# A change to a kernel

A Trainium2 kernel in raw Bass. Each change is traced through the code before it is run; then its result is given, and at the end why.

## The inputs

From the reference program:

~~~python
kernel_name = 'mk_cond_seq_d2_seqx_r8_b96f96'
~~~

The reference program's inputs, by name, type and shape:

~~~text
x: float32 [2, 512, 144]
cond_1152: float32 [2, 144]
L0_cond_ln1_w: float32 [144]
L0_cond_ln1_b: float32 [144]
L0_cond_wq: float32 [144, 144]
L0_cond_wk: float32 [144, 144]
L0_cond_wv: float32 [144, 144]
L0_cond_wo: float32 [144, 144]
L0_cond_wo_b: float32 [144]
L0_cond_ln2_w: float32 [144]
L0_cond_ln2_b: float32 [144]
L0_cond_fc1_w: float32 [144, 576]
L0_cond_fc1_b: float32 [576]
L0_cond_fc2_w: float32 [576, 144]
L0_cond_fc2_b: float32 [144]
L0_cond_ada_w: float32 [144, 864]
L0_cond_ada_b: float32 [864]
L1_cond_w_adaln: float32 [144, 864]
L1_cond_b_adaln: float32 [864]
L1_cond_w_qkv: float32 [144, 432]
L1_cond_b_qkv: float32 [432]
L1_cond_w_proj: float32 [144, 144]
L1_cond_b_proj: float32 [144]
L1_cond_w_gate: float32 [144, 4]
L1_cond_w1: float32 [4, 144, 576]
L1_cond_b1: float32 [4, 576]
L1_cond_w2: float32 [4, 576, 144]
L1_cond_b2: float32 [4, 144]
~~~

## The kernel

This version passes the check below. Parts that the changes do not touch are left out, as marked.

~~~python
import concourse.bass as bass
from concourse import mybir
from contextlib import ExitStack
fp32 = mybir.dt.float32
bf16 = mybir.dt.bfloat16
ALU = mybir.AluOpType
ACT = mybir.ActivationFunctionType
AX = mybir.AxisListType
P = 128
B, S, D = 2, 512, 144
T = S // P
C = B * T
NH, HD = 16, 9
G4 = 4
NHG = NH // G4
NPAIR = B * NH // 2
DT = D - P
NPART = 6
TR_ = NPART * DT
TB_ = TR_ + 3
HID = 4 * D
E = 4
NM0 = -(-HID // P)
NM1 = E * HID // P
PW = 64
MXC = NPART * HD
NN = 2 * D + 2 * TR_
NG = 4 * D
NA = 4 * NN + NG
EPS = (1e-5, 1e-6)
Q_PART = ((0, 1, 2), (3, 4), (5,))
K_PART = ((0, 3, 5), (1, 4), (2,))
def two_blocks(nc, x, cond_t, consts, ada, rows, wqkv, w_tails, wo, w1, we_tails, w2, out):
    ctx = ExitStack()
    with ctx:
        def sb(name, shape, dt=fp32):
            return ctx.enter_context(nc.sbuf_tensor(name, shape, dt))
        def sem(name):
            return ctx.enter_context(nc.semaphore(name))
        A_PROB, A_KT, A_QT, A_QK = 0, 16384, 16384 + 8192, 16384 + 8192 + 4096
        arena = sb("arena", [P, A_QK + 8192])
        def f32(off, n):
            return arena[:, off:off + n]
        def b16(off, n):
            return arena[:, off:off + n].bitcast(bf16)
        prob = f32(A_PROB, 16384).rearrange("p (u h c q) -> p u h c q", u=2, h=G4, c=T)
        kT = b16(A_KT, 8192).rearrange("p (b h s) -> p b h s", b=B, h=NH)
        qT = b16(A_QT, 4096).rearrange("p (b r s) -> p b r s", b=B, r=NH // 2)
        qk = b16(A_QK, 8192).rearrange("p (k b t h c) -> p k b t h c", k=2, b=B, t=T, h=NH)
# ... lines 50 to 76 left out
        NW = 2 * 3 * D + HID + E
        w_src = f32(A_QT, NW)
        NS = NW - 3 * D
        w_a = b16(A_QT + NW, NS // 2)
        w_b = f32(A_QT + NW + NS // 2, NS)
        w_c = b16(A_QT + NW + NS // 2 + NS, NS // 2)
        assert NW + 2 * NS <= 4096
        NE = E * HID
# ... lines 85 to 94 left out
        X = sb("X", [P, C, D])
        qkv = sb("qkv", [P, C, 3 * D])
        o_tok = sb("o_tok", [P, C, D])
        wq_m = sb("wq_m", [P, 2, 3 * D])
        w_tail = sb("w_tail", [P, NW], bf16)
        we_tail = sb("we_tail", [P, NE], bf16)
        w1d = sb("w1d", [P, HID])
        wog_m = sb("wog_m", [P, B, 2, D])
        wog_t = sb("wog_t", [DT, B, 2, D])
        w2g = sb("w2g", [P, B, NM0, D])
        gbias = sb("gbias", [P, B, 3, D])
        graw = we_tail[:, :].bitcast(fp32)[:, 0:3 * B * D].rearrange("p (s b d) -> p s b d", s=3, b=B)
        g_last = sb("g_last", [P, B, D])
        NC_ = (P, 4, 4, 4, NM0 + NM1, E)
        cst = sb("cst", [P, sum(NC_)])
        idf, cm, ct, pick, b1c, gate_m = [cst[:, sum(NC_[:n]):sum(NC_[:n + 1])] for n in range(6)]
# ... lines 111 to 126 left out
        spl = sb("spl", [P, 2, T, G4 * HD])
# ... lines 128 to 136 left out
        ps = ctx.enter_context(nc.psum_tensor("ps", [P, 8, 512], fp32))
        psb = [ps[:, n, :].bitcast(bf16) for n in range(8)]
        TRB, PVB = 7, 6
        NAMES = """x_in0 x_in1 cond_in consts_in ada1_in adat_in adag_in adar_in gb_in wo_in w2d_in wq_in wt_in
        wt2_in w1d_in et_in one_v ones_h
        we_in out_done id_b silu_a silu_v mod_mm mod_v cb_v gate_mm gates_v gated kt_zero qk_pad vs_pad
        wt_v et_v half_set ln_stats ln_aggr ln_ve ln_y ln_z ln_zt ln_ht ln_r
        qkv_mm qkv_ev xb o_tr oT_ev oTt_ev proj_mm x_new fc1_mm gelu fc2_mm lg_mm route ln_tail gates_a bias2 moe_mm
        moe_acc fin""".split()
        s = {n: sem(n) for n in NAMES}
        AT = """st ex sm mx nstep tq tk evq evk pv oev ot on vs spv spa spp qz""".split()
        a = [{n: sem(f"{n}{l}") for n in AT} for l in range(2)]
        block = ctx.enter_context(nc.Block())
        def pos(i, k):
            q, r = divmod(k, 4)
            hg = i + q
            return min(max(hg, 0), NHG - 1) if isinstance(i, int) else hg, r // 2, r % 2
        LOOP0, LOOPN = 4, 8
        def halves(eng, half):
            for h in range(-3, LOOP0):
                half(0, h, True)
            with eng.Fori(0, LOOPN // 4) as i:
                for k in range(LOOP0, LOOP0 + 4):
                    half(i, k, False)
            for h in range(LOOP0 + LOOPN, NPAIR + 4):
                half(0, h, True)
        def has(i, k, peeled, lo=0):
            return not peeled or lo <= 4 * i + k < NPAIR
        @block.sync
        def _(sp):
            sp.dma_start(X[:, 0:T, :], x[0:S, :].rearrange("(c p) d -> p c d", p=P)).then_inc(s["x_in0"], 16)
            sp.dma_start(ada_m[:, 0:NN], ada[0:P, 0:NN]).then_inc(s["ada1_in"], 16)
            sp.dma_start(ada_t[0:DT + 1, :], ada[P:D + 1, :]).then_inc(s["adat_in"], 16)
            sp.dma_start(cst[:, :], consts).then_inc(s["consts_in"], 16)
            sp.dma_start(X[:, T:C, :], x[S:B * S, :].rearrange("(c p) d -> p c d", p=P)).then_inc(s["x_in1"], 16)
            sp.dma_start(w_src[0:TB_, 0:3 * D], w_tails[:, 0:3 * D]).then_inc(s["wt_in"], 16)
            sp.dma_start(ada_m[:, NN:NN + NG], ada[0:P, NN:NN + NG]).then_inc(s["adag_in"], 16)
            sp.dma_start(wq_m[:, :, :], wqkv.rearrange("l p f -> p l f")).then_inc(s["wq_in"], 16)
            sp.dma_start(ada_m[:, NN + NG:NA], ada[0:P, NN + NG:NA]).then_inc(s["adar_in"], 16)
            sp.dma_start(w_src[0:TB_, 3 * D:NW], w_tails[:, 3 * D:NW]).then_inc(s["wt2_in"], 16)
            sp.dma_start(w1d[:, :], w1[0:P, 0:HID]).then_inc(s["w1d_in"], 16)
            sp.dma_start(w2g[:, 1, 0:NM0 - 1, :], w2[0:(NM0 - 1) * P, :].rearrange("(m p) d -> p m d", p=P)).then_inc(s["w2d_in"], 16)
            sp.dma_start(w2g[0:64, 1, NM0 - 1, :], w2[(NM0 - 1) * P:HID, :]).then_inc(s["w2d_in"], 16)
            sp.wait_ge(a[0]["on"], 16)
            sp.dma_start(e_src[0:TR_, :], we_tails).then_inc(s["et_in"], 16)
            sp.wait_ge(a[1]["tq"], NPAIR)
            sp.dma_start(w1e, w1[0:P, HID:HID + NE]).then_inc(s["we_in"], 16)
            sp.dma_start(w2e, w2[HID:HID + NE, :].rearrange("(m p) d -> p m d", p=P)).then_inc(s["we_in"], 16)
            sp.dma_start(b2_row.rearrange("p e d -> p (e d)"), rows[:, 3 * D:7 * D].partition_broadcast(P)).then_inc(s["we_in"], 16)
            for c in range(C):
                sp.wait_ge(s["fin"], 2 * (c + 1))
                sp.dma_start(out[c * P:(c + 1) * P, :], X[:, c, :]).then_inc(s["out_done"], 16)
            sp.wait_ge(s["out_done"], 16 * C)
        def split_pool(pool, l, hg, b):
            for kq, where in ((0, Q_PART), (1, K_PART)):
                v = qkv[:, b * T:(b + 1) * T, bass.ds(kq * D + hg * (G4 * HD), G4 * HD)]
                v4 = v.rearrange("p t (h d) -> p t h d", h=G4)
                r = spg[:, kq]
                r4 = r.rearrange("p t (h d) -> p t h d", h=G4)
                def put(g):
                    return qk[:, kq, b, :, bass.ds(hg * G4, G4), g * HD:(g + 1) * HD]
                yield v4, r4, put, where
        @block.gpsimd
        def _(pool):
            def rstd(n, b):
                pool.wait_ge(s["ln_ve"], 2 * n + b + 1)
                pool.tensor_tensor(ln4[:, 1, b, :], ln4[:, 0, b, :], minus_half[:, :], ALU.pow).then_inc(s["ln_y"], 1)
# ... lines 204 to 206 left out
            pool.memset(vS[:, :, :, :, 0:1], 1.0).then_inc(s["vs_pad"], 1)
            pool.memset(qk.rearrange("p k b t h c -> p (k b t h) c")[:, :, MXC:PW], 0.0).then_inc(s["qk_pad"], 1)
            pool.wait_ge(s["qk_pad"], 1)
            pool.memset(qk[:, 1].rearrange("p b t h c -> p (b t h) c")[:, :, MXC:MXC + 3], 1.0).then_inc(s["qk_pad"], 1)
            pool.wait_ge(s["half_set"], 1)
            rstd(0, 0)
            rstd(0, 1)
            pool.dma_start(wog_m[:, 1], wo[:, 0:P, :].rearrange("l p f -> p l f")).then_inc(s["wo_in"], 16)
            pool.dma_start(wog_t[:, 1], wo[:, P:D, :].rearrange("l p f -> p l f")).then_inc(s["wo_in"], 16)
            pool.dma_start(gbias[:, 1].rearrange("p n d -> p (n d)"), rows[:, 0:3 * D].partition_broadcast(P)).then_inc(s["gb_in"], 16)
            kz = kT.rearrange("p b (r two) s -> p (b r) two s", two=2)
            pool.wait_ge(s["ln_y"], 2)
            pool.memset(kz[64:128, :, 0, :].bitcast(fp32), 0.0).then_inc(s["kt_zero"], 1)
            pool.wait_ge(s["kt_zero"], 1)
            pool.memset(kz[0:64, :, 1, :].bitcast(fp32), 0.0).then_inc(s["kt_zero"], 1)
            pool.wait_ge(s["kt_zero"], 2)
            def fold_gates():
                pool.wait_ge(s["gates_a"], 3)
                pool.wait_ge(s["wo_in"], 32)
                pool.wait_ge(s["gb_in"], 16)
                for b in range(B):
                    for l in range(2):
                        pool.tensor_tensor(wog_m[:, b, l, :], wog_m[:, 1, l, :], graw[:, 2 * l, b, :], ALU.mult).then_inc(s["gated"], 1)
                        pool.tensor_tensor(wog_t[:, b, l, :], wog_t[:, 1, l, :], graw[0:DT, 2 * l, b, :], ALU.mult).then_inc(s["gated"], 1)
                for b in range(B):
                    for n, sec in enumerate((0, 2, 1)):
                        pool.tensor_tensor(gbias[:, b, n, :], gbias[:, 1, n, :], graw[:, sec, b, :], ALU.mult).then_inc(s["gated"], 1)
                pool.wait_ge(s["gated"], 14)
            def fold_fc2():
                pool.wait_ge(s["w2d_in"], 32)
                for b in range(B):
                    for m in range(NM0):
                        r = P if m < NM0 - 1 else HID - P * (NM0 - 1)
                        pool.tensor_tensor(w2g[0:r, b, m, :], w2g[0:r, 1, m, :], graw[0:r, 1, b, :], ALU.mult).then_inc(s["gated"], 1)
            def add_bias(n):
                for c in range(C):
                    pool.tensor_tensor(X[:, c, :], X[:, c, :], gbias[:, c // T, n, :], ALU.add).then_inc(s["xb"], 1)
            for l in range(2):
                q = a[l]
                def stage_v(i, u, first):
                    if not first:
                        pool.wait_ge(q["pv"], 8 * i + 4 * u - 4)
                    v = qkv[:, u * T:(u + 1) * T, bass.ds(2 * D + i * (G4 * HD), G4 * HD)]
                    pool.tensor_copy(vS[:, u, :, :, 1:1 + HD], v.rearrange("p t (h d) -> p t h d", h=G4)).then_inc(q["vs"], 1)
# ... lines 251 to 265 left out
                def round_of(i):
                    for u in range(B):
                        split_group(i, u, 2 * i + (u - 2))
                        stage_v(i - 1, u, False)
# ... lines 270 to 296 left out
        def _(act):
# ... lines 298 to 302 left out
            def modulate(n, b):
                if n == 0:
                    act.wait_ge(s["mod_v"], 6)
                elif n == 1:
                    act.wait_ge(s["mod_v"], MODV)
                act.wait_ge(s["ln_zt"], 4 * n + 2 * b + 1)
                act.activation(hT[:, b, :], ps[:, b, :], ACT.Identity,
                               scale=ab_m[:, n // 2, n % 2, 0, b:b + 1],
                               bias=ab_m[:, n // 2, n % 2, 1, b:b + 1]).then_inc(s["ln_ht"], 1)
                act.wait_ge(s["ln_zt"], 4 * n + 2 * b + 2)
                for d in (t_a, t_h):
                    act.activation(d[0:TR_, b, :], ps[0:TR_, 2 + b, :], ACT.Identity,
                                   scale=ab_t[:, n // 2, n % 2, 0, b:b + 1],
                                   bias=ab_t[:, n // 2, n % 2, 1, b:b + 1]).then_inc(s["ln_tail"], 1)
            for l in range(2):
                q = a[l]
                modulate(2 * l, 0)
                modulate(2 * l, 1)
                for c in range(C):
                    act.wait_ge(s["qkv_mm"], 8 * l + c + 1)
                    act.activation(qkv[:, c, :], ps[:, 4 + c % 4, 0:3 * D], ACT.Copy).then_inc(s["qkv_ev"], 1)
                for b in range(B):
                    for kq, where in ((0, Q_PART), (1, K_PART)):
                        v4 = qkv[:, b * T:(b + 1) * T, kq * D:kq * D + G4 * HD].rearrange("p t (h d) -> p t h d", h=G4)
                        act.wait_ge(s["qkv_ev"], 8 * l + 4 * b + 4)
                        for g in where[0][1:]:
                            act.activation(qk[:, kq, b, :, 0:G4, g * HD:(g + 1) * HD], v4, ACT.Copy).then_inc(q["spa"], 1)
                        act.wait_ge(q["spv"], 8 * b + 4 * kq + 2)
                        g = where[1][1]
                        act.activation(qk[:, kq, b, :, 0:G4, g * HD:(g + 1) * HD],
                                       spl[:, kq].rearrange("p t (h d) -> p t h d", h=G4), ACT.Copy).then_inc(q["spa"], 1)
                def half(i, k, peeled):
                    hg, b, pp = pos(i, k)
                    if l == 0 and peeled and k == -2:
                        for n in range(3):
                            w = min(3, 8 - 3 * n) * D
                            act.wait_ge(s["gate_mm"], 1)
                            to = (we_tail[:, :].bitcast(fp32)[:, n * w:(n + 1) * w] if n < 2 else
                                  g_last[:, :, :].rearrange("p b d -> p (b d)"))
                            act.activation(to, ps[:, n, 0:w], ACT.Copy).then_inc(s["gates_a"], 1)
                    for j in range(T):
                        if has(i, k, peeled):
                            if j == 0 and not (peeled and 4 * i + k < 4):
                                act.wait_ge(q["pv"], 8 * i + 2 * (k - pp) - 4)
                            act.wait_ge(q["st"], 16 * i + 4 * k + j + 1)
                            act.activation(prob[:, b, 2 * pp:2 * pp + 2, j, :], ps[:, 2 * (j % 2):2 * (j % 2) + 2, :],
                                           ACT.Exp, scale=1.0 / 3.0).then_inc(q["ex"], 1)
                        if j == 0 and k % 2 == 0 and (not peeled or 4 <= 4 * i + k <= NPAIR + 2):
                            g = 2 * i + (k - 4) // 2
                            act.wait_ge(q["pv"], 4 * g + 4)
                            act.activation(oS[:, :], ps[:, PVB, :], ACT.Copy).then_inc(q["oev"], 1)
                        if j == 0 and has(i, k + 3, peeled):
                            hg3, b3, p3 = pos(i, k + 3)
                            act.wait_ge(q["tk"], 4 * i + k + 4)
                            if l == 0 and peeled and k == -3:
                                act.wait_ge(s["kt_zero"], 2)
                                act.wait_ge(s["wt_v"], 8)
                            for hh in range(2):
                                act.activation(kT[64 * hh:64 * hh + 64, b3, bass.ds(4 * hg3 + 2 * p3 + hh, 1), :],
                                               psb[TRB][64 * hh:64 * hh + 64, 0:S].rearrange("p (a s) -> p a s", a=1),
                                               ACT.Copy).then_inc(q["evk"], 1)
                            act.activation(qT[:, b3, bass.ds(2 * hg3 + p3, 1), :],
                                           psb[TRB][:, S:2 * S].rearrange("p (a s) -> p a s", a=1),
                                           ACT.Copy).then_inc(q["evk"], 1)
                halves(act, half)
                for b in range(B):
                    act.wait_ge(s["o_tr"], 4 * l + 2 * b + 1)
                    act.activation(oT[:, b, :], ps[:, b, :], ACT.Copy).then_inc(s["oT_ev"], 1)
                modulate(2 * l + 1, 0)
                modulate(2 * l + 1, 1)
# ... lines 373 to 387 left out
        def _(v):
            def parts_of_weights(src, ta, tb, tc, dst, name, at, rows=TR_):
                v.tensor_copy(ta, src).then_inc(s[name], 1)
                v.wait_ge(s[name], at + 1)
                v.scalar_tensor_tensor(tb, ta, pick[0:rows, 2:3], src, ALU.mult, ALU.add).then_inc(s[name], 1)
                v.wait_ge(s[name], at + 2)
                v.tensor_copy(tc, tb).then_inc(s[name], 1)
                v.wait_ge(s[name], at + 3)
                v.scalar_tensor_tensor(dst, tc, pick[0:rows, 3:4], tb, ALU.mult, ALU.add).then_inc(s[name], 1)
            def silu():
                v.wait_ge(s["silu_a"], 2)
                v.tensor_scalar(c_m[:, 2, :], c_m[:, 1, :], 1.0, None, ALU.add).then_inc(s["silu_v"], 1)
                v.tensor_scalar(c_t[0:DT, 2, :], c_t[0:DT, 1, :], 1.0, None, ALU.add).then_inc(s["silu_v"], 1)
                v.wait_ge(s["silu_v"], 2)
                v.reciprocal(c_m[:, 3, :], c_m[:, 2, :]).then_inc(s["silu_v"], 1)
                v.reciprocal(c_t[0:DT, 3, :], c_t[0:DT, 2, :]).then_inc(s["silu_v"], 1)
                v.wait_ge(s["silu_v"], 4)
                v.wait_ge(s["one_v"], 1)
                v.tensor_tensor(c_m[:, 4, :], c_m[:, 0, :], c_m[:, 3, :], ALU.mult).then_inc(s["silu_v"], 1)
                v.tensor_tensor(c_t[0:DT, 4, :], c_t[0:DT, 0, :], c_t[0:DT, 3, :], ALU.mult).then_inc(s["silu_v"], 1)
            def stats(n, b):
                for t in range(T):
                    if n == 0:
                        v.wait_ge(s[f"x_in{b}"], 16)
                    else:
                        v.wait_ge(s["x_new"], 8 * (n - 1) + b * T + t + 1)
                    v.bn_stats(st6[:, b, t, :], X[:, b * T + t, :]).then_inc(s["ln_stats"], 1)
                for t in range(T):
                    v.wait_ge(s["ln_stats"], 8 * n + 4 * b + t + 1)
                    v.bn_aggr(mv[:, b, t, :], st6[:, b, t, :]).then_inc(s["ln_aggr"], 1)
                v.wait_ge(s["ln_aggr"], 8 * n + 4 * b + 4)
                v.tensor_scalar(ln4[:, 0, b, :], mv[:, b, :, 1], EPS[n // 2], None, ALU.add).then_inc(s["ln_ve"], 1)
            def normalise(n, b):
                v.wait_ge(s["ln_y"], 2 * n + b + 1)
                for t in range(T):
                    v.tensor_scalar(z[:, b, t, 0:P], X[:, b * T + t, 0:P], mv[:, b, t, 0:1], ln4[:, 1, b, t:t + 1],
                                    ALU.subtract, ALU.mult).then_inc(s["ln_z"], 1)
                for t in range(T):
                    v.tensor_scalar(z[:, b, t, P:P + TR_].rearrange("p (g d) -> p g d", g=NPART),
                                    X[:, b * T + t, P:D].rearrange("p (g d) -> p g d", g=1).to_broadcast([P, NPART, DT]),
                                    mv[:, b, t, 0:1], ln4[:, 1, b, t:t + 1],
                                    ALU.subtract, ALU.mult).then_inc(s["ln_z"], 1)
            def tails(n, b):
                at = 6 * n + 3 * b
                v.wait_ge(s["ln_tail"], 4 * n + 2 * b + 2)
                v.scalar_tensor_tensor(t_b[0:TR_, b, :], t_a[0:TR_, b, :], pick[0:TR_, 0:1], t_h[0:TR_, b, :],
                                       ALU.mult, ALU.add).then_inc(s["ln_r"], 1)
                v.wait_ge(s["ln_r"], at + 1)
                v.tensor_copy(t_c[0:TR_, b, :], t_b[0:TR_, b, :]).then_inc(s["ln_r"], 1)
                v.wait_ge(s["ln_r"], at + 2)
                v.scalar_tensor_tensor(hR[0:TR_, b, :], t_c[0:TR_, b, :], pick[0:TR_, 1:2], t_b[0:TR_, b, :],
                                       ALU.mult, ALU.add).then_inc(s["ln_r"], 1)
            def modulation0(n, at):
                halves_ = ((sc1_m, ab_m, cm, 0, P), (sc1_t, ab_t, ct, 16, TR_))
                bank = 4 if n == 0 else 3
                for sc, ab, col, o, r in halves_:
                    v.tensor_scalar(sc[:, n, :], ps[0:r, bank, o + (2 * n + 1) * B:o + (2 * n + 2) * B], 1.0, None, ALU.add).then_inc(s["mod_v"], 1)
                v.wait_ge(s["mod_v"], at + 2)
                for sc, ab, col, o, r in halves_:
                    v.tensor_scalar(ab[:, 0, n, 0, :], sc[:, n, :], col[0:r, 2 * n:2 * n + 1], None, ALU.mult).then_inc(s["mod_v"], 1)
                    v.scalar_tensor_tensor(ab[:, 0, n, 1, :], sc[:, n, :], col[0:r, 2 * n + 1:2 * n + 2],
                                           ps[0:r, bank, o + 2 * n * B:o + (2 * n + 1) * B], ALU.mult, ALU.add).then_inc(s["mod_v"], 1)
            def modulation1():
                for ab, o, r in ((ab_m, 0, P), (ab_t, 16, TR_)):
                    cols = ps[0:r, 3, o + 4 * B:o + 8 * B].rearrange("p (n m b) -> p n m b", n=2, m=2)
                    v.tensor_scalar(ab[:, 1, :, 0, :], cols[:, :, 1, :], 1.0, None, ALU.add).then_inc(s["mod_v"], 1)
                    v.tensor_copy(ab[:, 1, :, 1, :], cols[:, :, 0, :]).then_inc(s["mod_v"], 1)
            def split_tails(at, lo, hi):
                cs, n = slice(lo, hi), hi - lo
                parts_of_weights(w_src[0:TB_, cs], w_a[0:TB_, 0:n], w_b[0:TB_, 0:n], w_c[0:TB_, 0:n], w_tail[0:TB_, cs], "wt_v", at, TB_)
            v.memset(c_t[0:DT + 1, 4, :], 1.0).then_inc(s["one_v"], 1)
            silu()
            stats(0, 0)
            stats(0, 1)
            normalise(0, 0)
            v.wait_ge(s["mod_mm"], 1)
            v.wait_ge(s["consts_in"], 16)
            modulation0(0, 0)
            normalise(0, 1)
            v.wait_ge(s["wt_in"], 16)
            split_tails(0, 0, 3 * D)
            for l in range(2):
                q = a[l]
                if l == 0:
                    tails(0, 0)
                    tails(0, 1)
                    v.tensor_copy(idb[:, :], idf[:, :]).then_inc(s["id_b"], 1)
                    v.wait_ge(s["silu_v"], 6)
                    v.tensor_copy(cb_m, c_m[:, 4, :].rearrange("p (b o) -> p b o", o=1).to_broadcast([P, B, P])).then_inc(s["cb_v"], 1)
                    v.tensor_copy(cb_t[0:DT + 1], c_t[:, 4, :].rearrange("p (b o) -> p b o", o=1).to_broadcast([DT + 1, B, P])).then_inc(s["cb_v"], 1)
                    v.wait_ge(s["wt_v"], 4)
                    v.wait_ge(s["wt2_in"], 16)
                    split_tails(4, 3 * D, NW)
                else:
                    normalise(2, 1)
                    tails(2, 0)
                    tails(2, 1)
                for b in range(B):
                    v.wait_ge(s["qkv_ev"], 8 * l + 4 * b + 4)
                    for kq, where in ((0, Q_PART), (1, K_PART)):
                        at = 8 * b + 4 * kq
                        v4 = qkv[:, b * T:(b + 1) * T, kq * D:kq * D + G4 * HD].rearrange("p t (h d) -> p t h d", h=G4)
                        r4 = spl[:, kq].rearrange("p t (h d) -> p t h d", h=G4)
                        def put(g):
                            return qk[:, kq, b, :, 0:G4, g * HD:(g + 1) * HD]
                        v.tensor_copy(put(where[0][0]), v4).then_inc(q["spv"], 1)
# ... lines 494 to 496 left out
                        v.tensor_tensor(r4, v4, put(where[0][0]), ALU.subtract).then_inc(q["spv"], 1)
                        v.wait_ge(q["spv"], at + 2)
                        v.tensor_copy(put(where[1][0]), r4).then_inc(q["spv"], 1)
                        v.wait_ge(q["spv"], at + 3)
                        v.tensor_tensor(put(where[2][0]), r4, put(where[1][0]), ALU.subtract).then_inc(q["spv"], 1)
                def half(i, k, peeled):
                    n4 = 4 * i + k
                    hg1, b1, p1 = pos(i, k + 1)
                    qm = qk[:, 0, b1, :, bass.ds(4 * hg1 + 2 * p1, 2), :]
                    m1 = mx[:, (k + 1) % 2]
                    do_q = has(i, k + 1, peeled)
                    if l == 0 and peeled and k == -1:
                        v.wait_ge(s["mod_mm"], 2)
                        modulation0(1, 6)
                        modulation1()
                    at = 16 * i + 4 * (k + 1)
                    do_o = k % 2 == 1 and (not peeled or 5 <= n4 <= NPAIR + 3)
                    if do_o:
                        hgo, bo, _ = pos(i, k - 5)
                        g = 2 * i + (k - 5) // 2
                        ot = ps[:, TRB, :].rearrange("p (t h c) -> p t h c", t=T, h=G4)
                        v.wait_ge(q["ot"], g + 1)
                        v.reciprocal(rc[:, :, :], ot[:, :, :, 0]).then_inc(q["on"], 1)
                    for n in range(8):
                        if has(i, k + 2, peeled):
                            v.wait_ge(q["sm"], 32 * i + 8 * (k + 2) + n + 1)
                            v.reduce_max(mx[:, k % 2, n // 2, n % 2:n % 2 + 1], ps[:, 4 + n % 2, :], AX.X).then_inc(q["mx"], 1)
                        if do_o and n == 0:
                            v.wait_ge(q["on"], 2 * g + 1)
                            v.tensor_tensor(o_tok[:, bo * T:(bo + 1) * T, bass.ds(hgo * (G4 * HD), G4 * HD)].rearrange("p t (h d) -> p t h d", h=G4),
                                            ot[:, :, :, 1:1 + HD],
                                            rc[:, :, :].rearrange("p t (h o) -> p t h o", o=1).to_broadcast([P, T, G4, HD]),
                                            ALU.mult).then_inc(q["on"], 1)
                        if do_q and n == 0:
                            v.wait_ge(q["mx"], 32 * i + 8 * (k + 1) + 8)
                            v.tensor_scalar(qm[:, :, :, MXC], m1, -1.0, None, ALU.mult).then_inc(q["nstep"], 1)
                        if do_q and n == 1:
                            v.wait_ge(q["nstep"], at + 1)
                            v.scalar_tensor_tensor(nmx[:, :, :], m1, -1.0, qm[:, :, :, MXC], ALU.mult, ALU.subtract).then_inc(q["nstep"], 1)
                        if do_q and n == 2:
                            v.wait_ge(q["nstep"], at + 2)
                            v.tensor_copy(qm[:, :, :, MXC + 1], nmx[:, :, :]).then_inc(q["nstep"], 1)
                        if do_q and n == 3:
                            v.wait_ge(q["nstep"], at + 3)
                            v.tensor_tensor(qm[:, :, :, MXC + 2], nmx[:, :, :], qm[:, :, :, MXC + 1], ALU.subtract).then_inc(q["nstep"], 1)
                        if do_q and n == 5:
                            v.wait_ge(q["tq"], n4 + 2)
                            v.tensor_copy(qT[:, b1, bass.ds(2 * hg1 + p1, 1), :],
                                          psb[TRB][:, 0:S].rearrange("p (a s) -> p a s", a=1)).then_inc(q["evq"], 1)
# ... lines 546 to 586 left out
            def chain(ins):
                nonlocal r
                ins.then_inc(s["moe_acc"], 1)
                r += 1
                v.wait_ge(s["moe_acc"], r)
# ... lines 592 to 616 left out
            for c in range(C):
                v.wait_ge(s["bias2"], E + (E - 1) * C + c + 1)
                for e in range(E):
# ... lines 620 to 623 left out
                    v.scalar_tensor_tensor(acc[:, c, :], ps[:, e, 0:D],
                                           cw[:, c, e:e + 1], acc[:, c, :], ALU.mult, ALU.add).then_inc(s["moe_acc"], 1)
                v.wait_ge(s["moe_acc"], r + (c + 1) * E)
                v.tensor_tensor(acc[:, c, :], acc[:, c, :], g_last[:, c // T, :], ALU.mult).then_inc(s["fin"], 1)
                v.wait_ge(s["fin"], 2 * c + 1)
                v.tensor_tensor(X[:, c, :], acc[:, c, :], X[:, c, :], ALU.add).then_inc(s["fin"], 1)
        @block.tensor
        def _(pe):
            mm = nc.tensor.matmul
            def columns(l, n):
                bank = 4 if (l, n) == (0, 0) else 3
                o = 0 if (l, n) == (0, 0) else NG + (2 * l + n) * NN
                for m in range(2):
                    at = (4 * l + 2 * n + m) * B
                    cs = slice(o + m * D, o + m * D + P)
                    mm(ps[:, bank, at:at + B], ada_m[:, cs], c_m[:, 4, :], start=True, stop=False)
                    mm(ps[:, bank, at:at + B], ada_t[0:DT + 1, cs], c_t[:, 4, :], start=False, stop=True)
                for m in range(2):
                    at = 16 + (4 * l + 2 * n + m) * B
                    cs = slice(o + 2 * D + m * TR_, o + 2 * D + (m + 1) * TR_)
                    mm(ps[0:TR_, bank, at:at + B], ada_m[:, cs], c_m[:, 4, :], start=True, stop=False)
                    last = mm(ps[0:TR_, bank, at:at + B], ada_t[0:DT + 1, cs], c_t[:, 4, :], start=False, stop=True)
                return last
            pe.wait_ge(s["ada1_in"], 16)
            pe.wait_ge(s["adat_in"], 16)
            pe.wait_ge(s["silu_v"], 6)
            columns(0, 0).then_inc(s["mod_mm"], 1)
            def gate_rows():
                pe.wait_ge(s["cb_v"], 2)
                pe.wait_ge(s["adag_in"], 16)
                for n in range(8):
                    g, b = divmod(n, B)
                    cs = slice(NN + g * D, NN + (g + 1) * D)
                    to = ps[:, n // 3, (n % 3) * D:(n % 3 + 1) * D]
                    mm(to, cb_m[:, b, :], ada_m[:, cs], start=True, stop=False)
                    last = mm(to, cb_t[0:DT + 1, b, :], ada_t[0:DT + 1, cs], start=False, stop=True)
                last.then_inc(s["gate_mm"], 1)
            def transpose_z(n, b):
                pe.wait_ge(s["ln_z"], 16 * n + 8 * b + 4)
                if n == 0:
                    pe.wait_ge(s["consts_in"], 16)
                for t in range(T):
                    last = pe.transpose(ps[:, b, t * P:(t + 1) * P], z[:, b, t, 0:P], idf[:, :])
                last.then_inc(s["ln_zt"], 1)
                pe.wait_ge(s["ln_z"], 16 * n + 8 * b + 8)
                for t in range(T):
                    last = pe.transpose(ps[0:TR_, 2 + b, t * P:(t + 1) * P], z[:, b, t, P:P + TR_], idf[:, :])
                last.then_inc(s["ln_zt"], 1)
            def normed(n, b):
                pe.wait_ge(s["ln_ht"], 2 * n + b + 1)
                pe.wait_ge(s["ln_r"], 3 * (2 * n + b + 1))
            for l in range(2):
                q = a[l]
                transpose_z(2 * l, 0)
                transpose_z(2 * l, 1)
                if l == 0:
                    pe.wait_ge(s["wq_in"], 16)
                    pe.wait_ge(s["wt_v"], 4)
                    pe.wait_ge(s["mod_v"], 6)
                else:
                    pe.wait_ge(s["x_new"], 16)
                    pe.wait_ge(s["ones_h"], 1)
                for c in range(C):
                    b, t = divmod(c, T)
                    normed(2 * l, b)
                    if c >= 4:
                        pe.wait_ge(s["qkv_ev"], 8 * l + c - 3)
                    mm(ps[:, 4 + c % 4, 0:3 * D], hT[:, b, t * P:(t + 1) * P], wq_m[:, l, :], start=True, stop=False)
                    kr = TB_ if l else TR_
                    mm(ps[:, 4 + c % 4, 0:3 * D], hR[0:kr, b, t * P:(t + 1) * P],
                       w_tail[0:kr, 3 * D * l:3 * D * (l + 1)], start=False, stop=True).then_inc(s["qkv_mm"], 1)
                def ready_kq(i, k, peeled):
                    n3 = 4 * i + k + 3
# ... lines 697 to 716 left out
                def ready_max(i, k, peeled):
                    if not has(i, k + 1, peeled):
                        return
                    pe.wait_ge(q["nstep"], 16 * i + 4 * (k + 1) + 4)
                    if peeled and k % 2 == 1 and k + 3 >= NPAIR:
                        pe.wait_ge(q["on"], 2 * ((k - 3) // 2))
                    pe.wait_ge(q["evk"], min(12 * i + 3 * (k + 4), 3 * NPAIR) if peeled else 12 * i + 3 * (k + 4))
                def half(i, k, peeled):
# ... lines 725 to 730 left out
                    def score_for_max(j, hh):
                        n = 2 * j + hh
                        if not (peeled and n4 == -2 and n < 2):
                            pe.wait_ge(q["mx"], 32 * i + 8 * (k + 2) + n - 1)
                        mm(ps[:, 4 + hh, :], qT[:, b2, bass.ds(2 * hg2 + p2, 1), j * P:(j + 1) * P],
                           kT[:, b2, bass.ds(4 * hg2 + 2 * p2 + hh, 1), :], start=True, stop=True).then_inc(q["sm"], 1)
# ... lines 737 to 752 left out
                    for j in range(T):
# ... lines 754 to 757 left out
                        if has(i, k, peeled):
                            if j == 0:
                                pe.wait_ge(q["evq"], n4 + 1)
                                if l == 0 and peeled and k == 0:
                                    pe.wait_ge(s["gates_a"], 3)
                                    pe.wait_ge(s["mod_v"], MODV)
                            if not (peeled and n4 == 0 and j < 2):
                                pe.wait_ge(q["ex"], 16 * i + 4 * k + j - 1)
                            for hh in range(2):
                                last = mm(ps[:, 2 * (j % 2) + hh, :],
                                          kT[:, b, bass.ds(4 * hg + 2 * pp + hh, 1), j * P:(j + 1) * P],
                                          qT[:, b, bass.ds(2 * hg + pp, 1), :], start=True, stop=True)
                            last.then_inc(q["st"], 1)
                        if has(i, k + 2, peeled):
                            if j == 0:
# ... lines 773 to 782 left out
                        if j == 0 and has(i, k + 3, peeled):
                            if not has(i, k + 2, peeled):
                                ready_kq(i, k, peeled)
                            for w, kq in ((0, 1), (1, 0)):
                                for t in range(T):
                                    last = pe.transpose(psb[TRB][:, w * S + t * P:w * S + (t + 1) * P],
                                                        qk[:, kq, b3, t, bass.ds(4 * hg3 + 2 * p3, 2), :], idb[:, :])
                            last.then_inc(q["tk"], 1)
                            if l == 0 and peeled and k == -3:
                                gate_rows()
                            if l == 0 and peeled and k == -2:
                                pe.wait_ge(s["adar_in"], 16)
                                columns(0, 1)
                                columns(1, 0)
                                columns(1, 1).then_inc(s["mod_mm"], 1)
                        if j == 2 and has(i, k + 1, peeled):
                            if not has(i, k + 2, peeled):
                                ready_max(i, k, peeled)
                            for t in range(T):
                                last = pe.transpose(psb[TRB][:, t * P:(t + 1) * P],
                                                    qk[:, 0, b1, t, bass.ds(4 * hg1 + 2 * p1, 2), :], idb[:, :])
                            last.then_inc(q["tq"], 1)
                        if j == 3 and not odd and (not peeled or 4 <= n4 <= NPAIR + 2):
                            g = 2 * i + (k - 4) // 2
# ... lines 807 to 833 left out
                transpose_z(2 * l + 1, 1)
                if l == 0:
                    pe.wait_ge(s["w1d_in"], 16)
                    pe.wait_ge(s["wt_v"], 8)
                    for n in range(B * NM0):
                        b, m = divmod(n, NM0)
                        r = P if m < NM0 - 1 else HID - P * (NM0 - 1)
# ... lines 841 to 870 left out
                    def up(b):
                        for m in range(NM1):
                            n = b * NM1 + m
                            if n >= 4:
                                pe.wait_ge(s["gelu"], B * NM0 + n - 3)
                            mm(ps[:, 4 + n % 4, :], w1e[:, m * P:(m + 1) * P], hT[:, b, :], start=True, stop=False)
                            mm(ps[:, 4 + n % 4, :], we_tail[0:TR_, m * P:(m + 1) * P], hR[0:TR_, b, :],
                               start=False, stop=True).then_inc(s["fc1_mm"], 1)
# ... lines 879 to 900 left out
GATED = 8 + 6 + 2 * NM0
MODV = 16
ROUTE = 1 + 3 * E + 7
_INS = ["x", "cond_t", "consts", "ada", "rows", "wqkv", "w_tails", "wo", "w1", "we_tails", "w2"]
def _lay_out(i):
# ... lines 906 to 908 left out
    def tail(w):
        return np.tile(w[P:D], (NPART, 1))
# ... lines 911 to 914 left out
    for w in ada:
        for lo in (0, 3):
            norms += [w[:, lo * D:(lo + 2) * D]] + [np.tile(w[:, m * D + P:(m + 1) * D], (1, NPART)) for m in (lo, lo + 1)]
# ... lines 918 to 926 left out
    pick = np.stack([-(k >= n).astype(np.float32) for k in (x_of, w_of) for n in (1, 2)], axis=1)
# ... lines 928 to 931 left out
    rows = np.concatenate([f[L0 + "wo_b"], f[L1 + "b_proj"], f[L0 + "fc2_b"], f[L1 + "b2"].reshape(-1),
                           ])[None]
# ... lines 934 to 951 left out
def kernel(**inputs):
# ... lines 953 to 959 left out
    for name in _INS:
        arr = _np.ascontiguousarray(laid[name])
        arrays[f"in_{name}"] = arr
        args.append(nc.dram_tensor(f"in_{name}", arr.shape, _mybir.dt.from_np(arr.dtype), kind="ExternalInput").ap())
    args.append(nc.dram_tensor("out_0", (B * S, D), _mybir.dt.float32, kind="ExternalOutput").ap())
# ... lines 965 to 968 left out
~~~

## The check

Each version is built for the chip and then run in the instruction-level simulator with its race detector on. The run must end, and the outputs must be finite and agree with the reference within bounds. A version can fail by a data race, a semaphore race, a deadlock, NaN or inf, wrong values, a read of memory that it has not written, or a refusal by the build. The simulator fills memory that was never written with NaN and refuses most reads of bytes that still belong to an earlier tile.

## Change 1, to the kernel above

~~~diff
--- before.py
+++ after.py
@@ -138,7 +138,7 @@
         psb = [ps[:, n, :].bitcast(bf16) for n in range(8)]
         TRB, PVB = 7, 6
         NAMES = """x_in0 x_in1 cond_in consts_in ada1_in adat_in adag_in adar_in gb_in wo_in w2d_in wq_in wt_in
-        wt2_in w1d_in et_in one_v ones_h
+        wt2_in w1d_in et_in one_v ones_h wt_p
         we_in out_done id_b silu_a silu_v mod_mm mod_v cb_v gate_mm gates_v gated kt_zero qk_pad vs_pad
         wt_v et_v half_set ln_stats ln_aggr ln_ve ln_y ln_z ln_zt ln_ht ln_r
         qkv_mm qkv_ev xb o_tr oT_ev oTt_ev proj_mm x_new fc1_mm gelu fc2_mm lg_mm route ln_tail gates_a bias2 moe_mm
@@ -177,6 +177,9 @@
             sp.dma_start(w1d[:, :], w1[0:P, 0:HID]).then_inc(s["w1d_in"], 16)
             sp.dma_start(w2g[:, 1, 0:NM0 - 1, :], w2[0:(NM0 - 1) * P, :].rearrange("(m p) d -> p m d", p=P)).then_inc(s["w2d_in"], 16)
             sp.dma_start(w2g[0:64, 1, NM0 - 1, :], w2[(NM0 - 1) * P:HID, :]).then_inc(s["w2d_in"], 16)
+            sp.dma_start(wog_m[:, 1], wo[:, 0:P, :].rearrange("l p f -> p l f")).then_inc(s["wo_in"], 16)
+            sp.dma_start(wog_t[:, 1], wo[:, P:D, :].rearrange("l p f -> p l f")).then_inc(s["wo_in"], 16)
+            sp.dma_start(gbias[:, 1].rearrange("p n d -> p (n d)"), rows[:, 0:3 * D].partition_broadcast(P)).then_inc(s["gb_in"], 16)
             sp.wait_ge(a[0]["on"], 16)
             sp.dma_start(e_src[0:TR_, :], we_tails).then_inc(s["et_in"], 16)
             sp.wait_ge(a[1]["tq"], NPAIR)
@@ -211,15 +214,6 @@
             pool.wait_ge(s["half_set"], 1)
             rstd(0, 0)
             rstd(0, 1)
-            pool.dma_start(wog_m[:, 1], wo[:, 0:P, :].rearrange("l p f -> p l f")).then_inc(s["wo_in"], 16)
-            pool.dma_start(wog_t[:, 1], wo[:, P:D, :].rearrange("l p f -> p l f")).then_inc(s["wo_in"], 16)
-            pool.dma_start(gbias[:, 1].rearrange("p n d -> p (n d)"), rows[:, 0:3 * D].partition_broadcast(P)).then_inc(s["gb_in"], 16)
-            kz = kT.rearrange("p b (r two) s -> p (b r) two s", two=2)
-            pool.wait_ge(s["ln_y"], 2)
-            pool.memset(kz[64:128, :, 0, :].bitcast(fp32), 0.0).then_inc(s["kt_zero"], 1)
-            pool.wait_ge(s["kt_zero"], 1)
-            pool.memset(kz[0:64, :, 1, :].bitcast(fp32), 0.0).then_inc(s["kt_zero"], 1)
-            pool.wait_ge(s["kt_zero"], 2)
             def fold_gates():
                 pool.wait_ge(s["gates_a"], 3)
                 pool.wait_ge(s["wo_in"], 32)
@@ -314,29 +308,39 @@
                     act.activation(d[0:TR_, b, :], ps[0:TR_, 2 + b, :], ACT.Identity,
                                    scale=ab_t[:, n // 2, n % 2, 0, b:b + 1],
                                    bias=ab_t[:, n // 2, n % 2, 1, b:b + 1]).then_inc(s["ln_tail"], 1)
+            act.wait_ge(s["wt_in"], 16)
+            act.activation(w_a[0:TR_, 0:3 * D], w_src[0:TR_, 0:3 * D], ACT.Copy).then_inc(s["wt_p"], 1)
             for l in range(2):
                 q = a[l]
                 modulate(2 * l, 0)
+                if l == 0:
+                    act.wait_ge(s["wt_p"], 2)
+                    act.activation(w_c[0:TR_, 0:3 * D], w_b[0:TR_, 0:3 * D], ACT.Copy).then_inc(s["wt_p"], 1)
                 modulate(2 * l, 1)
+                def copies(b, kq, where):
+                    v4 = qkv[:, b * T:(b + 1) * T, kq * D:kq * D + G4 * HD].rearrange("p t (h d) -> p t h d", h=G4)
+                    act.wait_ge(s["qkv_ev"], 8 * l + 4 * b + 4)
+                    for g in where[0][1:]:
+                        act.activation(qk[:, kq, b, :, 0:G4, g * HD:(g + 1) * HD], v4, ACT.Copy).then_inc(q["spa"], 1)
+                    act.wait_ge(q["spv"], 8 * b + 4 * kq + 2)
+                    g = where[1][1]
+                    act.activation(qk[:, kq, b, :, 0:G4, g * HD:(g + 1) * HD],
+                                   spl[:, kq].rearrange("p t (h d) -> p t h d", h=G4), ACT.Copy).then_inc(q["spa"], 1)
                 for c in range(C):
                     act.wait_ge(s["qkv_mm"], 8 * l + c + 1)
                     act.activation(qkv[:, c, :], ps[:, 4 + c % 4, 0:3 * D], ACT.Copy).then_inc(s["qkv_ev"], 1)
-                for b in range(B):
-                    for kq, where in ((0, Q_PART), (1, K_PART)):
-                        v4 = qkv[:, b * T:(b + 1) * T, kq * D:kq * D + G4 * HD].rearrange("p t (h d) -> p t h d", h=G4)
-                        act.wait_ge(s["qkv_ev"], 8 * l + 4 * b + 4)
-                        for g in where[0][1:]:
-                            act.activation(qk[:, kq, b, :, 0:G4, g * HD:(g + 1) * HD], v4, ACT.Copy).then_inc(q["spa"], 1)
-                        act.wait_ge(q["spv"], 8 * b + 4 * kq + 2)
-                        g = where[1][1]
-                        act.activation(qk[:, kq, b, :, 0:G4, g * HD:(g + 1) * HD],
-                                       spl[:, kq].rearrange("p t (h d) -> p t h d", h=G4), ACT.Copy).then_inc(q["spa"], 1)
+                    if c == 5:
+                        copies(0, 0, Q_PART)
+                    if c == 6:
+                        copies(0, 1, K_PART)
+                copies(1, 0, Q_PART)
+                copies(1, 1, K_PART)
                 def half(i, k, peeled):
                     hg, b, pp = pos(i, k)
-                    if l == 0 and peeled and k == -2:
+                    if l == 0 and peeled and k == -1:
                         for n in range(3):
                             w = min(3, 8 - 3 * n) * D
-                            act.wait_ge(s["gate_mm"], 1)
+                            act.wait_ge(s["gate_mm"], min(3 * n + 3, 8))
                             to = (we_tail[:, :].bitcast(fp32)[:, n * w:(n + 1) * w] if n < 2 else
                                   g_last[:, :, :].rearrange("p b d -> p (b d)"))
                             act.activation(to, ps[:, n, 0:w], ACT.Copy).then_inc(s["gates_a"], 1)
@@ -356,7 +360,7 @@
                             act.wait_ge(q["tk"], 4 * i + k + 4)
                             if l == 0 and peeled and k == -3:
                                 act.wait_ge(s["kt_zero"], 2)
-                                act.wait_ge(s["wt_v"], 8)
+                                act.wait_ge(s["wt_v"], 4)
                             for hh in range(2):
                                 act.activation(kT[64 * hh:64 * hh + 64, b3, bass.ds(4 * hg3 + 2 * p3 + hh, 1), :],
                                                psb[TRB][64 * hh:64 * hh + 64, 0:S].rearrange("p (a s) -> p a s", a=1),
@@ -439,7 +443,7 @@
                                        ALU.mult, ALU.add).then_inc(s["ln_r"], 1)
             def modulation0(n, at):
                 halves_ = ((sc1_m, ab_m, cm, 0, P), (sc1_t, ab_t, ct, 16, TR_))
-                bank = 4 if n == 0 else 3
+                bank = 4 if n == 0 else 7
                 for sc, ab, col, o, r in halves_:
                     v.tensor_scalar(sc[:, n, :], ps[0:r, bank, o + (2 * n + 1) * B:o + (2 * n + 2) * B], 1.0, None, ALU.add).then_inc(s["mod_v"], 1)
                 v.wait_ge(s["mod_v"], at + 2)
@@ -449,13 +453,16 @@
                                            ps[0:r, bank, o + 2 * n * B:o + (2 * n + 1) * B], ALU.mult, ALU.add).then_inc(s["mod_v"], 1)
             def modulation1():
                 for ab, o, r in ((ab_m, 0, P), (ab_t, 16, TR_)):
-                    cols = ps[0:r, 3, o + 4 * B:o + 8 * B].rearrange("p (n m b) -> p n m b", n=2, m=2)
+                    cols = ps[0:r, 7, o + 4 * B:o + 8 * B].rearrange("p (n m b) -> p n m b", n=2, m=2)
                     v.tensor_scalar(ab[:, 1, :, 0, :], cols[:, :, 1, :], 1.0, None, ALU.add).then_inc(s["mod_v"], 1)
                     v.tensor_copy(ab[:, 1, :, 1, :], cols[:, :, 0, :]).then_inc(s["mod_v"], 1)
             def split_tails(at, lo, hi):
                 cs, n = slice(lo, hi), hi - lo
                 parts_of_weights(w_src[0:TB_, cs], w_a[0:TB_, 0:n], w_b[0:TB_, 0:n], w_c[0:TB_, 0:n], w_tail[0:TB_, cs], "wt_v", at, TB_)
             v.memset(c_t[0:DT + 1, 4, :], 1.0).then_inc(s["one_v"], 1)
+            kz = kT.rearrange("p b (r two) s -> p (b r) two s", two=2)
+            v.memset(kz[64:128, :, 0, :].bitcast(fp32), 0.0).then_inc(s["kt_zero"], 1)
+            v.memset(kz[0:64, :, 1, :].bitcast(fp32), 0.0).then_inc(s["kt_zero"], 1)
             silu()
             stats(0, 0)
             stats(0, 1)
@@ -463,21 +470,28 @@
             v.wait_ge(s["mod_mm"], 1)
             v.wait_ge(s["consts_in"], 16)
             modulation0(0, 0)
+            v.wait_ge(s["wt_p"], 1)
+            v.scalar_tensor_tensor(w_b[0:TR_, 0:3 * D], w_a[0:TR_, 0:3 * D], pick[0:TR_, 2:3],
+                                   w_src[0:TR_, 0:3 * D], ALU.mult, ALU.add).then_inc(s["wt_p"], 1)
             normalise(0, 1)
-            v.wait_ge(s["wt_in"], 16)
-            split_tails(0, 0, 3 * D)
+            v.wait_ge(s["wt_p"], 3)
+            v.scalar_tensor_tensor(w_tail[0:TR_, 0:3 * D], w_c[0:TR_, 0:3 * D], pick[0:TR_, 3:4],
+                                   w_b[0:TR_, 0:3 * D], ALU.mult, ALU.add).then_inc(s["wt_p"], 1)
             for l in range(2):
                 q = a[l]
                 if l == 0:
                     tails(0, 0)
                     tails(0, 1)
+                    v.wait_ge(s["mod_mm"], 2)
+                    modulation0(1, 6)
+                    modulation1()
                     v.tensor_copy(idb[:, :], idf[:, :]).then_inc(s["id_b"], 1)
                     v.wait_ge(s["silu_v"], 6)
                     v.tensor_copy(cb_m, c_m[:, 4, :].rearrange("p (b o) -> p b o", o=1).to_broadcast([P, B, P])).then_inc(s["cb_v"], 1)
                     v.tensor_copy(cb_t[0:DT + 1], c_t[:, 4, :].rearrange("p (b o) -> p b o", o=1).to_broadcast([DT + 1, B, P])).then_inc(s["cb_v"], 1)
-                    v.wait_ge(s["wt_v"], 4)
+                    v.wait_ge(s["wt_p"], 4)
                     v.wait_ge(s["wt2_in"], 16)
-                    split_tails(4, 3 * D, NW)
+                    split_tails(0, 3 * D, NW)
                 else:
                     normalise(2, 1)
                     tails(2, 0)
@@ -505,10 +519,6 @@
                     qm = qk[:, 0, b1, :, bass.ds(4 * hg1 + 2 * p1, 2), :]
                     m1 = mx[:, (k + 1) % 2]
                     do_q = has(i, k + 1, peeled)
-                    if l == 0 and peeled and k == -1:
-                        v.wait_ge(s["mod_mm"], 2)
-                        modulation0(1, 6)
-                        modulation1()
                     at = 16 * i + 4 * (k + 1)
                     do_o = k % 2 == 1 and (not peeled or 5 <= n4 <= NPAIR + 3)
                     if do_o:
@@ -631,7 +641,7 @@
         def _(pe):
             mm = nc.tensor.matmul
             def columns(l, n):
-                bank = 4 if (l, n) == (0, 0) else 3
+                bank = 4 if (l, n) == (0, 0) else 7
                 o = 0 if (l, n) == (0, 0) else NG + (2 * l + n) * NN
                 for m in range(2):
                     at = (4 * l + 2 * n + m) * B
@@ -648,16 +658,16 @@
             pe.wait_ge(s["adat_in"], 16)
             pe.wait_ge(s["silu_v"], 6)
             columns(0, 0).then_inc(s["mod_mm"], 1)
-            def gate_rows():
+            def gate_rows(lo, hi):
                 pe.wait_ge(s["cb_v"], 2)
                 pe.wait_ge(s["adag_in"], 16)
-                for n in range(8):
+                for n in range(lo, hi):
                     g, b = divmod(n, B)
                     cs = slice(NN + g * D, NN + (g + 1) * D)
                     to = ps[:, n // 3, (n % 3) * D:(n % 3 + 1) * D]
                     mm(to, cb_m[:, b, :], ada_m[:, cs], start=True, stop=False)
                     last = mm(to, cb_t[0:DT + 1, b, :], ada_t[0:DT + 1, cs], start=False, stop=True)
-                last.then_inc(s["gate_mm"], 1)
+                last.then_inc(s["gate_mm"], hi - lo)
             def transpose_z(n, b):
                 pe.wait_ge(s["ln_z"], 16 * n + 8 * b + 4)
                 if n == 0:
@@ -677,8 +687,12 @@
                 transpose_z(2 * l, 0)
                 transpose_z(2 * l, 1)
                 if l == 0:
+                    pe.wait_ge(s["adar_in"], 16)
+                    columns(0, 1)
+                    columns(1, 0)
+                    columns(1, 1).then_inc(s["mod_mm"], 1)
                     pe.wait_ge(s["wq_in"], 16)
-                    pe.wait_ge(s["wt_v"], 4)
+                    pe.wait_ge(s["wt_p"], 4)
                     pe.wait_ge(s["mod_v"], 6)
                 else:
                     pe.wait_ge(s["x_new"], 16)
@@ -688,6 +702,8 @@
                     normed(2 * l, b)
                     if c >= 4:
                         pe.wait_ge(s["qkv_ev"], 8 * l + c - 3)
+                    if l == 0 and c == 3:
+                        pe.wait_ge(s["mod_v"], MODV)
                     mm(ps[:, 4 + c % 4, 0:3 * D], hT[:, b, t * P:(t + 1) * P], wq_m[:, l, :], start=True, stop=False)
                     kr = TB_ if l else TR_
                     mm(ps[:, 4 + c % 4, 0:3 * D], hR[0:kr, b, t * P:(t + 1) * P],
@@ -760,7 +776,6 @@
                                 pe.wait_ge(q["evq"], n4 + 1)
                                 if l == 0 and peeled and k == 0:
                                     pe.wait_ge(s["gates_a"], 3)
-                                    pe.wait_ge(s["mod_v"], MODV)
                             if not (peeled and n4 == 0 and j < 2):
                                 pe.wait_ge(q["ex"], 16 * i + 4 * k + j - 1)
                             for hh in range(2):
@@ -789,12 +804,9 @@
                                                         qk[:, kq, b3, t, bass.ds(4 * hg3 + 2 * p3, 2), :], idb[:, :])
                             last.then_inc(q["tk"], 1)
                             if l == 0 and peeled and k == -3:
-                                gate_rows()
-                            if l == 0 and peeled and k == -2:
-                                pe.wait_ge(s["adar_in"], 16)
-                                columns(0, 1)
-                                columns(1, 0)
-                                columns(1, 1).then_inc(s["mod_mm"], 1)
+                                gate_rows(0, 4)
+                        if l == 0 and peeled and k == -1:
+                            gate_rows(4 + j, 5 + j)
                         if j == 2 and has(i, k + 1, peeled):
                             if not has(i, k + 2, peeled):
                                 ready_max(i, k, peeled)
@@ -834,7 +846,7 @@
                 transpose_z(2 * l + 1, 1)
                 if l == 0:
                     pe.wait_ge(s["w1d_in"], 16)
-                    pe.wait_ge(s["wt_v"], 8)
+                    pe.wait_ge(s["wt_v"], 4)
                     for n in range(B * NM0):
                         b, m = divmod(n, NM0)
                         r = P if m < NM0 - 1 else HID - P * (NM0 - 1)
~~~

### Trace

1. The diff, in order.
- NAMES: adds semaphore `wt_p`.
- SP: takes over the `wog_m`, `wog_t` and `gbias` loads (`wo_in`, `gb_in`).
- Pool: loses those loads, both `kz` memsets and the waits on `ln_y` 2 and `kt_zero`.
- ACT: copies into `w_a` and `w_c` (`wt_p`); q/k copies interleaved with the qkv evacuations; gate evacuation moved from k = -2 to k = -1 with `gate_mm` thresholds 3, 6, 8; `wt_v` 8 becomes 4.
- DVE: modulation reads bank 7 instead of 3; `kz` memsets arrive; the first tail split is shared with ACT on rows 0:TR_; second-norm modulation moves before the head splits.
- PE: `columns` into bank 7 and issued before qkv; `gate_rows(lo, hi)` as 0..3 at k = -3 and one row per j at k = -1; the `mod_v` MODV wait moves to c == 3; `wt_v` 8 becomes 4.

2. SP loads. All three precede `sp.wait_ge(a[0]["on"], 16)`, so no compute holds them back. `wo_in` still gets 2 × 16 = 32 before `pool.wait_ge(s["wo_in"], 32)`, the full count, and `gb_in` gets 16. The destinations are plain SBUF tensors outside the arena, and SP already issues a `partition_broadcast` load. Closed.

3. `wt_p`. ACT makes it 1 after `wt_in`. DVE waits 1, writes `w_b`, makes it 2. ACT waits 2, writes `w_c`, makes it 3. DVE waits 3, writes `w_tail[0:TR_, 0:3*D]`, makes it 4. Each increment follows a wait on the previous value, so no wait can be met by two different orders. Are rows TR_ to TB_ of those columns read? PE uses `kr = TB_ if l else TR_`, so layer 0 reads 96 rows; layer 1 reads columns 3D:6D, which `split_tails(0, 3 * D, NW)` writes with TB_ rows. `pick` is loaded: DVE waited on `consts_in` before it. Width 432 fits in `w_a` with NS = 1444 - 432 = 1012. Sound.

4. `wt_v` now ends at 4, after the remaining split. ACT's wait of 4 at k = -3 still means that `w_src` through `w_c` in the qT area are finished with, and PE's later wait of 4 covers the fc1 tails. Whether an unprinted line waits for 8 cannot be told.

5. `kz` on DVE. The two memsets cover partitions 64:128 and 0:64, disjoint, and each increments `kt_zero`; ACT waits 2 before its first kT write. The removed `ln_y` 2 wait might have protected an overlay of the kT range, but lines 50 to 76 are left out. The printed weights sit at A_QT, above the kT words. No fault can be shown.

6. Bank 7. PE issues `columns(0,1)`, `(1,0)`, `(1,1)` after both z transposes; the last makes `mod_mm` 2. DVE reads after that wait and makes `mod_v` 6 + 6 + 4 = 16 = MODV. The qkv matmul with c = 3 targets bank 4 + 3 = 7 and waits `mod_v` 16 first. Does this cycle? DVE reaches the modulation after `tails(0, 1)`, which needs ACT's `modulate(0, 1)`, which needs transposes already issued and `wt_p` 2, which DVE provides earlier. No cycle.

7. ACT copies during qkv. `copies(0, 0, ...)` after c = 5 waits `qkv_ev` 4 and `spv` 2. DVE delivers `spv` 2 after its own `qkv_ev` 4 wait, and lines 494 to 496 are not printed. The second call waits `spv` 6 - 0 = 4 × 1 + 2 = 6 for b = 0, kq = 1; DVE gets there after four increments for kq = 0. Batch order on both engines is b 0 q, b 0 k, b 1 q, b 1 k. Consistent.

8. Gate rows and banks. Row n goes to bank n // 3: rows 0 to 2 bank 0, 3 to 5 bank 1, 6 and 7 bank 2. At k = -3 the call increments `gate_mm` by hi - lo = 4. At k = -1, j = 0, 1, 2, 3 issue rows 4, 5, 6, 7 and raise it to 5, 6, 7, 8. ACT reads bank 0 at 3 or more, bank 1 at 6, bank 2 at 8, so each bank is finished when read. No bank conflict.

9. Can ACT and PE both get through half k = -1? ACT's block stands at the top of its half, before `for j in range(T)`: its third trip waits `min(9, 8)` = 8. Only afterwards, at j == 0 with `has(i, k + 3, peeled)` (pair 2), does ACT wait `tk` 3 and evacuate kT and qT, three `evk` increments. Halves -3 and -2 gave 3 + 3, so while ACT waits for `gate_mm` 8, `evk` stands at 6.

10. On PE, half k = -1 transposes pair 2's k and q into all of `psb[TRB]` at j = 0 (`tk` 3). At j = 2 it transposes pair 0's q into `psb[TRB][:, 0:S]`, over bytes that ACT must have evacuated first. The guard is `ready_max`, which for i = 0, k = -1 waits `evk` at `min(3 * 3, 48)` = 9. The printed call at j == 2 is skipped because `has(0, 1)` is true (pair 1 exists), so the call for this half lies in the left-out lines of the same loop, and it has to stand before the j = 2 transposes for the passing code to be free of a race on bank 7.

11. Followed in order: row 4 at j = 0 (`gate_mm` 5), row 5 at j = 1 (6), row 6 at j = 2 at the latest (7). Row 7 is issued only at j = 3, behind PE's wait for `evk` 9. ACT needs `gate_mm` 8 before it produces `evk` 7 to 9. `evk` is incremented nowhere else printed, and row 7 has no other issuer. Each engine waits for the other. Before the change all gate rows were issued at k = -3 and ACT read them at k = -2, so no such ring existed.

12. Does an escape exist? If `ready_max` stood before row 6 the ring is the same, with `gate_mm` stuck lower. If it stood after the j = 2 transposes, the old code would have overwritten an unread bank. The Pool side adds nothing: `fold_gates` just waits `gates_a` 3, which then never comes.

13. Weighing: the `gate_mm` / `evk` ring is met on every schedule, in layer 0 before the first probability. The unseen overlay of kT and the hidden `wt_v` waits are only possibilities. The forecast is a hang, resting on the placement of `ready_max` that bank 7 forces.

Verdict before the run: it deadlocks (chance of passing: 6 in 100).

### Result

The version deadlocked.

~~~text
DeadlockException: Deadlock detected!
simulate(): machine quiescent with 29 timeline(s) still parked — deadlock:
  core 0 I-1949: parked on SemWait { wait: SyncWait { sync_type: semaphore, id: 165, ant_name: Some("sm0"), wait_mode: sem_ge_imm, wait_value: Some(14), wait_reg: None }, receive_overhead_ns: 7 }
  core 0 I-3877: parked on SemWait { wait: SyncWait { sync_type: semaphore, id: 171, ant_name: Some("evk0"), wait_mode: sem_ge_imm, wait_value: Some(9), wait_reg: None }, receive_overhead_ns: 12 }
  core 0 I-69: parked on SemWait { wait: SyncWait { sync_type: semaphore, id: 175, ant_name: Some("on0"), wait_mode: sem_ge_imm, wait_value: Some(16), wait_reg: None }, receive_overhead_ns: 0 }
[cut]
~~~

## Trying a fix

Step 11 found this ring. `evk0` at 9 is PE's wait before gate row 7; `sm0` at 14 is DVE waiting for pair 1's sixth score, which PE has not issued. `on0` at 16 is SP's later wait. ACT's line is cut. ACT must evacuate pair 2 before waiting for the gates.

~~~diff
--- before.py
+++ after.py
@@ -338,11 +338,4 @@
                 def half(i, k, peeled):
                     hg, b, pp = pos(i, k)
-                    if l == 0 and peeled and k == -1:
-                        for n in range(3):
-                            w = min(3, 8 - 3 * n) * D
-                            act.wait_ge(s["gate_mm"], min(3 * n + 3, 8))
-                            to = (we_tail[:, :].bitcast(fp32)[:, n * w:(n + 1) * w] if n < 2 else
-                                  g_last[:, :, :].rearrange("p b d -> p (b d)"))
-                            act.activation(to, ps[:, n, 0:w], ACT.Copy).then_inc(s["gates_a"], 1)
                     for j in range(T):
                         if has(i, k, peeled):
@@ -369,4 +362,11 @@
                                            psb[TRB][:, S:2 * S].rearrange("p (a s) -> p a s", a=1),
                                            ACT.Copy).then_inc(q["evk"], 1)
+                    if l == 0 and peeled and k == -1:
+                        for n in range(3):
+                            w = min(3, 8 - 3 * n) * D
+                            act.wait_ge(s["gate_mm"], min(3 * n + 3, 8))
+                            to = (we_tail[:, :].bitcast(fp32)[:, n * w:(n + 1) * w] if n < 2 else
+                                  g_last[:, :, :].rearrange("p b d -> p (b d)"))
+                            act.activation(to, ps[:, n, 0:w], ACT.Copy).then_inc(s["gates_a"], 1)
                 halves(act, half)
                 for b in range(B):
~~~

ACT now raises `evk` to 9 from `tk` 3 alone, so PE reaches j = 3 and brings `gate_mm` to 8. ACT then makes `gates_a` 3 before its own half 0, and PE still waits for that before writing banks 0 to 3. No count changes. The remaining risks are a left-out wait, such as one in Pool's schedule around `fold_gates`, and a race that the hang hid, for instance around the moved `kz` memsets. Chance of passing: 76 in 100.

The patched version passed the check.

The passing run confirms that moving the block breaks the ring; the patched version was not run on a chip. The patch cures the fault and adds no wait. It gives up only copying the gates ahead of pair 2's evacuation. "ACT must evacuate pair 2 before waiting for the gates" is too strong: issuing both row 6 and row 7 before PE's `evk` wait would also break the ring. The call that makes this wait is in left-out lines; that it precedes rows 6 and 7 is inferred, since no line is left out between row 6's call at j = 2 and the transposes that the wait must guard.

## Why change 1 failed

A wait may not stand ahead of work that the engine it waits for needs before the last increment that the wait counts. The rule comes from the code. Before the change all gate rows were issued at k = -3, before any wait in half k = -1, so ACT's block at the head of half k = -2 held back nothing that they needed. A chip would hang too (not run): the Trainium skill's page "Debugging Trainium Hangs" names unsatisfiable semaphore waits as a cause.

The trace in hindsight. The forecast was right, and by the real cause, which steps 9 to 11 hold. Step 7 is garbled where it says "`spv` 6 - 0 = 4 × 1 + 2 = 6": the value is 6, but 6 - 0 is no part of 8 * b + 4 * kq + 2. Step 11 is wrong that row 6 brings `gate_mm` to 7: `gate_rows(4 + j, 5 + j)` stands directly before the j = 2 transposes, so the wait for `evk` 9 is ahead of row 6 as well, and `gate_mm` stays at 6, the case that step 12 allowed for. Steps 10 to 12 placed `ready_max` by inference, since its call in this half is left out; the message confirms the wait for 9, and the patched version's pass bears out the order. Steps 4 and 5 left open a hidden `wt_v` 8 wait and the kT overlay; the patched version keeps both of those changes, so neither fails the check.

To carry over. When one engine's work is spread over a loop's trips and another engine's wait for the total is put at the head of the matching trip, check whether the work behind that wait feeds a wait which the first engine meets before its last piece.
